# A change to a kernel

A Trainium2 kernel in raw Bass. Each change is traced through the code before it is run; then its result is given, and at the end why.

## The inputs

The reference program's inputs, by name, type and shape:

~~~text
x: float32 [8, 100, 256]
ctx_512: float32 [8, 361, 128]
L0_attn_Wk: float32 [256, 256]
L0_attn_bk: float32 [256]
L0_attn_Wv: float32 [256, 1024]
L0_attn_bv: float32 [1024]
L0_attn_Wf: float32 [1024, 256]
L0_attn_bf: float32 [256]
L0_xattn_Wq: float32 [256, 256]
L0_xattn_bq: float32 [256]
L0_xattn_Wk: float32 [128, 256]
L0_xattn_bk: float32 [256]
L0_xattn_Wv: float32 [128, 256]
L0_xattn_bv: float32 [256]
L0_ffn_W_shared: float32 [256, 256]
L0_ffn_b_shared: float32 [256]
L0_ffn_W_experts: float32 [8, 256, 256]
L0_ffn_b_experts: float32 [8, 256]
L0_ffn_W_router: float32 [8, 256]
L0_ffn_b_router: float32 [8]
L1_attn_w_qkv: float32 [768, 256]
L1_attn_w_proj: float32 [256, 256]
L1_attn_b_proj: float32 [256]
L1_xattn_Wq: float32 [256, 256]
L1_xattn_bq: float32 [256]
L1_xattn_Wk: float32 [128, 256]
L1_xattn_bk: float32 [256]
L1_xattn_Wv: float32 [128, 256]
L1_xattn_bv: float32 [256]
L1_xattn_Wo: float32 [256, 256]
L1_xattn_bo: float32 [256]
L1_ffn_centroids: float32 [8, 256]
L1_ffn_routing_bias: float32 [8]
L1_ffn_Wfc_r: float32 [8, 1024, 256]
L1_ffn_Wproj_r: float32 [8, 256, 1024]
L1_ffn_Wfc_sh: float32 [2, 1024, 256]
L1_ffn_Wproj_sh: float32 [2, 256, 1024]
L2_attn_w_qkv: float32 [256, 768]
L2_attn_b_qkv: float32 [768]
L2_attn_w_proj: float32 [256, 256]
L2_attn_b_proj: float32 [256]
L2_xattn_Wq: float32 [256, 1024]
L2_xattn_Wk: float32 [128, 1024]
L2_xattn_Wv: float32 [128, 1024]
L2_xattn_Wo: float32 [1024, 256]
L2_xattn_bo: float32 [256]
L2_ffn_w1_w: float32 [1024, 256]
L2_ffn_w1_s: float32 [1024]
L2_ffn_w2_w: float32 [1024, 256]
L2_ffn_w2_s: float32 [1024]
L2_ffn_h1_w: float32 [1024, 1024]
L2_ffn_h1_s: float32 [1024]
L2_ffn_h2_w: float32 [1024, 1024]
L2_ffn_h2_s: float32 [1024]
L2_ffn_w3_w: float32 [256, 1024]
L2_ffn_w3_s: float32 [256]
L3_attn_Wq: float32 [256, 256]
L3_attn_Wk: float32 [256, 64]
L3_attn_Wv: float32 [256, 64]
L3_attn_Wo: float32 [256, 256]
L3_xattn_Wq: float32 [256, 256]
L3_xattn_Wkv: float32 [512, 128]
L3_xattn_Wo: float32 [256, 256]
L3_ffn_gru_w_ih: float32 [3072, 256]
L3_ffn_gru_w_hh: float32 [3072, 1024]
L3_ffn_expr_w: float32 [1024, 256]
L3_ffn_ctx_w: float32 [1024, 256]
L3_ffn_ctx_b: float32 [1024]
L3_ffn_gate_w: float32 [8, 512, 256]
L3_ffn_up_w: float32 [8, 512, 256]
L3_ffn_down_w: float32 [8, 256, 512]
L3_ffn_shared_gate_w: float32 [512, 256]
L3_ffn_shared_up_w: float32 [512, 256]
L3_ffn_shared_down_w: float32 [256, 512]
~~~

## The kernel

This version passes the check below. Parts that the changes do not touch are left out, as marked.

~~~python
from contextlib import ExitStack, contextmanager
import numpy as np
import concourse.bass as bass
from concourse import mybir
F32 = mybir.dt.float32
I32 = mybir.dt.int32
ACT = mybir.ActivationFunctionType
ALU = mybir.AluOpType
AX = mybir.AxisListType.X
B, S, D, E = 8, 100, 256, 8
T = B * S
P = 128
C = D // P
NK, KR, KC = 361, 121, 3
NKP = KR * KC
CTX = 128
H = 16
HD = D // H
F1, E1 = 1024, 10
F2 = 1024
# ... lines 21 to 26 stand in the diff
def packing(*items):
# ... lines 28 to 34 left out
WA, WA_N = packing(
# ... lines 36 to 53 left out
AT_FW2 = 27900
AT_PJ3 = 31996
AT_FW = 34300
AT_WORK2 = 38396
AT_W12 = 39304
# ... lines 59 to 70 left out
class Count:
    def __init__(self, eng, sems):
        self.eng, self.sems = eng, sems
        self.before, self.now = dict(d_evac=2, a_evac=2), {}
        self.lap, self.per, self.parity = None, {}, {"d": 0, "a": 0}
    def add(self, key, n=1):
        self.now[key] = self.now.get(key, 0) + n
        return self.now[key]
# ... lines 79 to 86 left out
    def wait(self, key, n):
        self.eng.wait_ge(self.sems[key], self.value(key, n))
# ... lines 89 to 102 left out
        self.now, self.lap, self.per = {}, None, {}
def build(nc, dram, out):
    with ExitStack() as ctx:
        def sb(name, shape):
            return ctx.enter_context(nc.sbuf_tensor(name, shape, F32))
        def scratch(name, shape):
            return nc.dram_tensor(name, shape, F32, kind="Internal").ap()
        X = sb("X", [S, B * D])
        XN = sb("XN", [S, B * D])
        XNT = sb("XNT", [P, C, T])
        const = sb("const_sb", [P, CONST_N])
        arena = sb("arena", [P, ARENA])
# ... lines 115 to 118 left out
        small = sb("small", [S, 16, B, E])
# ... lines 120 to 123 left out
        peaks2 = sb("peaks2", [S, 3, 4, 2])
# ... lines 125 to 132 stand in the diff
            at, n = pack[name]
# ... lines 134 to 140 left out
        ident, ones, ones8 = cst("ident"), cst("ones"), cst("ones8")[0:1, :]
# ... lines 142 to 153 left out
        def block_of(at_, *dims):
            n_ = int(np.prod(dims))
# ... lines 156 to 169 stand in the diff
        pair_y = block_of(AT_PAIRS + 3328, 2, D)
# ... lines 171 to 187 left out
        g0 = 30720
        def gru(n):
            nonlocal g0
            a = arena[:, g0:g0 + n]
            g0 += n
# ... lines 193 to 204 stand in the diff
        xw_out = gru(2 * 3072).rearrange("p (i n) -> p i n", i=2)
        cb = gru(1024)
# ... lines 207 to 222 stand in the diff
            if start is not None:
# ... lines 224 to 293 left out
        assert 7168 <= at - B * NKP and at <= AT_WC, at
        names = (
# ... lines 296 to 309 stand in the diff
        RING = {"d": 4, "a": 6}
        MARK = {}
# ... lines 312 to 318 left out
        def before(table, ph, i, own=0):
# ... lines 320 to 328 left out
        def columns_of(b, n=1):
# ... lines 330 to 341 left out
        EXACT = ((0, 121), (121, 241), (241, 361))
# ... lines 343 to 353 left out
        def _(pe):
# ... lines 355 to 362 left out
            def full(ring, last):
                last.then_inc(sem[ring + "_full"], 1)
                n.add(ring + "_full")
# ... lines 366 to 371 left out
            def tokens(ring, parts, cols, bias=None):
                u, k = open_unit(ring)
                for i, (a, b) in enumerate(parts):
                    last = nc.tensor.matmul(u[0:S, 0:cols], a, b, start=i == 0, stop=bias is None and i == len(parts) - 1)
                if bias is not None:
                    last = nc.tensor.matmul(u[0:S, 0:cols], ones[0:1, 0:S], bias, start=False, stop=True)
                full(ring, last)
                return k
            passed = {}
            def wait(name, value):
                if passed.get(name, 0) < value:
                    pe.wait_ge(sem[name], value)
                    passed[name] = value
# ... lines 385 to 743 left out
            def stream(ph):
                for i in range(-3, items_of(ph) + 2):
                    if i == (-1 if ph == "C" else -3):
                        wait("set_done", 1 + "ABC".index(ph))
                    now, then = kind_of(ph, i), kind_of(ph, i + 1)
                    past, later = kind_of(ph, i - 1), kind_of(ph, i + 2)
# ... lines 750 to 812 left out
            def all_features(ring, parts, half):
                u, k = open_unit(ring)
                for i, (w, x) in enumerate(parts):
                    last = nc.tensor.matmul(u[:, 0:HALF], w, x[:, half * HALF:(half + 1) * HALF],
# ... lines 817 to 825 stand in the diff
                    for kk in range(C):
                        last = nc.tensor.matmul(u[0:S, b * E:(b + 1) * E], XNT[:, kk, b * S:(b + 1) * S], w[:, kk, :],
                                                start=kk == 0, stop=kk == C - 1)
                full("d", last)
# ... lines 830 to 836 left out
            def sort_pairs(stage):
# ... lines 838 to 840 left out
                for b in range(B - 1):
                    later = u[0:S, (b + 1) * E:B * E].rearrange("p (b e) -> p b e", e=E)
# ... lines 843 to 880 left out
            pe.wait_ge(sem["l_shared"], 16)
# ... lines 882 to 885 left out
            pe.wait_ge(sem["l_shared"], 32)
# ... lines 887 to 923 left out
            pe.wait_ge(sem["l_w3"], 32)
            down(h0T, w3, 8)
            pe.wait_ge(sem["l_wc"], 16)
            pe.wait_ge(sem["l_ctxs"], 48)
# ... lines 928 to 942 stand in the diff
            pe.wait_ge(sem["l_cw"], 32)
            pe.wait_ge(sem["zeroed"], 1)
            u, k = open_unit("d")
            for j in range(4):
                for kk in range(C):
                    nc.tensor.matmul(u[32 * j:32 * j + 32, 0:256], mean[:, kk, :], cw[:, kk, 256 * j:256 * j + 256],
                                     start=kk == 0, stop=False, skip_group_check=True)
                last = nc.tensor.matmul(u[32 * j:32 * j + 32, 0:256], ones8, cb[0:1, 256 * j:256 * j + 256],
                                        start=False, stop=True, skip_group_check=True)
# ... lines 952 to 957 stand in the diff
                for ub in blocks:
                    for j in range(4):
                        last = nc.tensor.matmul(banks[32 * j:32 * j + 32, 2 * c + i, 0:384].rearrange("p (g n) -> p g n", g=3),
# ... lines 961 to 963 left out
            pe.wait_ge(sem["l_whh"], 16 * 32)
            with pe.Fori(0, S // 2) as t:
                for i in range(2):
                    pe.wait_ge(sem["h_turned"], 4 * t + 2 * i + 1)
                    gates(i, 0, (0, 1, 2, 3), opens=True)
                    gates(i, 1, (0, 1), opens=True)
                    pe.wait_ge(sem["h_turned"], 4 * t + 2 * i + 2)
# ... lines 971 to 984 stand in the diff
                    u, k = open_unit(ring)
# ... lines 986 to 1004 left out
            pe.wait_ge(sem["l_up%d" % shared_slot], load_of(1, shared_slot))
# ... lines 1006 to 1012 left out
            for t in range(PAIR_TILES + 1):
# ... lines 1014 to 1016 left out
                    ups.append(gated_up(t))
# ... lines 1018 to 1024 stand in the diff
            def take():
                n.next("a_full")
                bank = RING["a"] + n.parity["a"]
                n.parity["a"] ^= 1
                n.add("a_evac")
                return banks[:, bank, :]
            def evac(dst, rows, cols, func=ACT.Copy, scale=1.0):
                nc.scalar.activation(dst, like(dst, take()[0:rows, 0:cols]), func, scale=scale).then_inc(sem["a_evac"], 1)
# ... lines 1033 to 1036 left out
            def evacuate(dst, rows, cols, *key, func=ACT.Copy, bias=0.0, scale=1.0):
                u, evac_ = taken(*key)
                nc.scalar.activation(dst, u[0:rows, 0:cols], func, bias=bias, scale=scale).then_inc(sem[evac_], 1)
            def group_work(ph, i, r):
                qA = mem[ph].get("qA")
                for s, kind in enumerate(KINDS[ph]):
                    for g in range(2):
# ... lines 1044 to 1048 left out
                        if kind == "band" and (at_, r) == (0, 3):
                            u, evac_ = taken(ph, s, g, "v")
                            dst = vS[0:S, 4 * g:4 * g + 4, :].rearrange("p b (j e) -> p b j e", j=4)[:, :, :, 0:HD]
# ... lines 1052 to 1090 left out
            def keys_of(ph, i, c):
                if kind_of(ph, i) == "whole":
                    dst, bias = k1[:, i % 2, c, :], wa("x_bk")[:, c:c + 1]
# ... lines 1094 to 1203 left out
            def turned_all():
                for b in range(B):
                    evac(XNT[:, :, b * S:(b + 1) * S], P, 2 * S)
# ... lines 1207 to 1227 left out
            for f in range(8):
                for half in range(2):
                    if 2 * f + half >= 2:
                        n.wait("d_evac", gated + 2 * f + half - 1)
                    u = take()
                    nc.scalar.activation(silu2[:, half, :], u[:, 0:HALF], ACT.Silu, scale=s2[:, 0, f:f + 1]
                                         ).then_inc(sem["a_evac"], 1)
            for i in range(16):
                dst = h1T if i < 8 else h0T
                for half in range(2):
                    u = take()
                    nc.scalar.activation(dst[:, i % 8, half * HALF:(half + 1) * HALF], u[:, 0:HALF], ACT.Gelu,
# ... lines 1240 to 1253 stand in the diff
                    for c in range(2):
                        k = 2 * i + c + 1
                        us = slice(c * P, (c + 1) * P)
                        act.wait_ge(sem["pre"], 4 * t + k)
                        nc.scalar.activation(rz[:, c, :], pre[:, c, :], ACT.Sigmoid).then_inc(sem["rz_done"], 1)
# ... lines 1259 to 1270 stand in the diff
            gated = n.got("d_evac")
            def gated_features(i):
                u = take()
                if i >= 2:
                    n.wait("d_evac", gated + i - 1 + (1 if i >= 4 else 0))
                nc.scalar.activation(silu3[:, i % 2, :], u[:, 0:HALF], ACT.Silu).then_inc(sem["a_evac"], 1)
            for i in range(2):
                gated_features(i)
            n.wait("gate_d", n.add("gate_d"))
            nc.scalar.activation(small[:, 12, :, 0], small[:, 11, :, 0], ACT.Exp).then_inc(sem["gate_e"], 1)
# ... lines 1281 to 1286 left out
        def _(dve):
            n = Count(dve, sem)
            steps = [0]
            def step(ins):
                steps[0] += 1
                ins.then_inc(sem["v_step"], 1)
                dve.wait_ge(sem["v_step"], steps[0])
            def settle():
                step(nc.vector.memset(idle[:, 0:1], 0.0))
            signals = [1]
            def signal(key, by=1):
                signals[0] += 1
                nc.vector.memset(idle[:, signals[0]:signals[0] + 1], 0.0).then_inc(sem[key], by)
# ... lines 1300 to 1308 left out
            def take():
                n.next("d_full")
                bank = RING["d"] + n.parity["d"]
                n.parity["d"] ^= 1
                n.add("d_evac")
                return banks[:, bank, :]
            def emptied(last):
                last.then_inc(sem["d_evac"], 1)
# ... lines 1317 to 1320 left out
            def evac(dst, rows, cols):
                emptied(nc.vector.tensor_copy(dst, like(dst, take()[0:rows, 0:cols])))
# ... lines 1323 to 1583 left out
            nc.vector.memset(stats[:, :, :], 0.0).then_inc(sem["d_evac"], 2)
            nc.vector.memset(small[:, :, :, :], 0.0).then_inc(sem["a_evac"], 2)
            nc.vector.memset(banks[:, 6:8, 4 * S:416], 0.0).then_inc(sem["psum_set"], 1)
            settle()
            dve.wait_ge(sem["l_x"], 16)
# ... lines 1589 to 1609 left out
            def phase_over():
                signal("phase")
# ... lines 1612 to 1644 left out
            def shared_rows(then=None):
                for b in range(B):
                    xs = X[:, b * D:(b + 1) * D]
                    emptied(nc.vector.tensor_tensor(xs, xs, take()[0:S, 0:D], ALU.add))
                    if then is not None:
                        own()
                        then(b)
                own()
            def pair_tiles(stage):
                def turned(t):
                    dve.wait_ge(sem["xt_full"], stage * PAIR_TILES + t + 1)
                    nc.vector.tensor_copy(pair_xT[:, t % 2].rearrange("p k t -> p (k t)"), banks[:, t % 2, 0:D]).then_inc(sem["xt_evac"], 1)
                turned(0)
                for t in range(PAIR_TILES + 1):
# ... lines 1659 to 1664 left out
                    if t >= 1:
                        k = t - 1
                        u = take()
                        if k >= 2:
# ... lines 1669 to 1675 stand in the diff
                        for b in range(2 * g, 2 * g + 2):
# ... lines 1677 to 1682 stand in the diff
            sort_tables()
            dve.wait_ge(sem["l_rb"], 32)
            u = take()
# ... lines 1686 to 1688 left out
            n.wait("d_evac", n.got("d_evac"))
# ... lines 1690 to 1712 left out
            dve.wait_ge(sem["l_w3"], 32)
# ... lines 1714 to 1721 left out
            phase_over()
            norm_all()
# ... lines 1724 to 1737 stand in the diff
                    own()
                    step(nc.vector.memset(xin[:, :, :, :], 0.0))
# ... lines 1740 to 1796 stand in the diff
            step(nc.vector.tensor_scalar(t(2), dots[:, 0], 1e-12, None, ALU.max))
            step(nc.vector.reciprocal(t(3), t(2)))
            step(nc.vector.tensor_tensor(t(4), dots[:, 0], t(3), ALU.mult))
            step(nc.vector.tensor_scalar(t(4), t(4), 1e-8, None, ALU.max))
            step(nc.vector.tensor_scalar(t(5), dots[:, 1], 1e-8, None, ALU.max))
            step(nc.vector.tensor_tensor(t(4), t(4), t(5), ALU.mult))
            step(nc.vector.reciprocal(t(5), t(4)))
# ... lines 1804 to 1829 stand in the diff
                n.next("a_evac")
                emptied(nc.vector.tensor_tensor(h3[:, i // 2, i % 2 * HALF:i % 2 * HALF + HALF], take()[:, 0:HALF], silu3[:, i % 2, :], ALU.mult))
# ... lines 1832 to 1834 left out
            shares(B)
# ... lines 1836 to 1843 stand in the diff
            def step(ins):
                steps[0] += 1
                ins.then_inc(sem["g_step"], 1)
                pool.wait_ge(sem["g_step"], steps[0])
# ... lines 1848 to 1929 left out
        def _(sp):
            def load(dst, name, s, n=16):
                sp.dma_start(dst, dram[name]).then_inc(sem[s], n)
# ... lines 1933 to 1937 left out
            def row_of(name):
                at_, n_ = WA[name]
# ... lines 1940 to 1960 left out
            for b in range(B):
                _, _, evac_, value = unit_of(("A", "pv", 3 * B + b))
                sp.wait_ge(sem[evac_], value)
                sp.dma_start(turned_rows[b], XNT[:, :, columns_of(b)]).then_inc(sem["o_turn"], 16)
# ... lines 1965 to 1969 left out
            fcs = dram["fc"].rearrange("(e p) n -> e p n", e=E1)
# ... lines 1971 to 1979 stand in the diff
            sp.dma_start(arena[:, 0:WB_USED], dram["WB"][:, 0:WB_USED]).then_inc(sem["l_wb"], 16)
# ... lines 1981 to 1984 left out
            sp.dma_start(mem["B"]["ctx"], ctx_rows).then_inc(sem["l_ctxs"], 16)
            sp.wait_ge(sem["l_wb"], 48)
            sp.dma_start(arena[16:17, WB["wo"][0]:WB["wo"][0] + D], bias_of("r_bo")).then_inc(sem["l_wb"], 16)
            def expert_of(t):
                return sp.value_load(tiles_i[0:1, t:t + 1], min_val=0, max_val=E - 1)
            def load_up(stage, t):
                if t == 1 and stage == 0:
                    sp.wait_ge(sem["a_full"], MARK["shared1_up"])
                if t == shared_slot and stage == 1:
                    sp.wait_ge(sem["d_full"], MARK["shared3_up"])
# ... lines 1995 to 2001 stand in the diff
                    sp.wait_ge(sem["d_full"], MARK["shared1_down"])
# ... lines 2003 to 2009 stand in the diff
                    sp.wait_ge(sem["xt_full"], stage * PAIR_TILES + t - 2)
# ... lines 2011 to 2031 left out
            gus = dram["gu"].rearrange("(e p) n -> e p n", e=E3)
            dns = dram["dn"].rearrange("(e p) n -> e p n", e=E3)
# ... lines 2034 to 2043 left out
                sp.dma_start(mem["C"]["ctx"], ctx_rows).then_inc(sem["l_ctxs"], 16)
# ... lines 2045 to 2056 left out
            for i in range(16):
                if i >= 4:
                    sp.wait_ge(sem["a_evac"], MARK["slots"][i - 4])
# ... lines 2060 to 2062 left out
            sp.wait_ge(sem["phase"], 4)
            load(arena[:, 24576:30720], "wih", "l_gru")
# ... lines 2065 to 2113 stand in the diff
                sp.dma_start(out[4 * g:4 * g + 4].rearrange("b s d -> s b d"), X[:, 4 * g * D:4 * g * D + 4 * D].rearrange("s (b d) -> s b d", b=4)
# ... lines 2115 to 2151 left out
def layouts(a):
# ... lines 2153 to 2195 left out
    return dict(
        const=pack(CONST, CONST_N, constants()), x=a["x"], ctxT=context.reshape(B * CTX, NKP),
        WA=pack(WA, WA_N, wa), WB=pack(WB, WB_N, wb), WC=pack(WC, WC_N, wc),
# ... lines 2199 to 2205 left out
        ew=rows_first(t("expr_w").T), gu=np.concatenate(gate_up, 0),
        dn=stack(list(t("down_w")) + [t("shared_down_w")]))
def kernel(**inputs):
# ... lines 2209 to 2212 left out
    dram = {name: nc.dram_tensor(name, m.shape, F32, kind="ExternalInput").ap() for name, m in arrays.items()}
# ... lines 2214 to 2216 left out
~~~

## The check

Each version is built for the chip and then run in the instruction-level simulator with its race detector on. The run must end, and the outputs must be finite and agree with the reference within bounds. A version can fail by a data race, a semaphore race, a deadlock, NaN or inf, wrong values, a read of memory that it has not written, or a refusal by the build. The simulator fills memory that was never written with NaN and refuses most reads of bytes that still belong to an earlier tile.

## Change 1, to the kernel above

~~~diff
--- before.py
+++ after.py
@@ -21,6 +21,9 @@
 F3, E3 = 512, 9
 G, ED = 1024, 128
 HALF = T // 2
+LAP = 10
+LAPS = S // LAP
+ROWS = LAP * B
 TILES = -(-T // P)
 EPS = 1e-5
 MASKED = -1e30
@@ -125,8 +128,10 @@
         rbias = sb("rbias", [S, E])
         banks = ctx.enter_context(nc.psum_tensor("banks", [P, 8, 512], F32))
         turned = scratch("turned", (B, D * S))
-        history = scratch("history", (B, S, G))
-        xw = scratch("xw", (T, 3 * G))
+        history = scratch("history", (S, B, G))
+        xw = scratch("xw", ((S + 2) * B, 3 * G))
+        shown = scratch("shown", (T, G))
+        score_rows = scratch("score_rows", (T, E))
         pair_rows = scratch("pair_rows", (PAIR_TILES * P, D))
         pair_outs = scratch("pair_outs", (PAIR_TILES * P, D))
         def cut(pack, base, name, *dims):
@@ -156,14 +161,15 @@
             names_ = "abc"[:len(dims)]
             a = arena[:, at_:at_ + n_]
             return a if len(dims) == 1 else a.rearrange("p (%s) -> p %s" % (" ".join(names_), " ".join(names_)), **dict(zip(names_[:-1], dims)))
-        up_at = (AT_W12, AT_FW, AT_FW2)
-        down_at = (AT_W12 + 2048, AT_FW + 2048, AT_PJ3)
-        up_w = [block_of(a_, 2, 1024) for a_ in up_at]
-        gate_up_w = [block_of(a_, 2, 2, 512) for a_ in up_at]
-        held_down = block_of(AT_PJ3 + 1024, 4, D)
+        up_at = ((AT_W12, AT_FW, AT_FW2), (0, 3072, 6144))
+        down_at = ((AT_W12 + 2048, AT_FW + 2048, AT_PJ3), (2048, 5120, 8192))
+        held_at = 9216
+        up_w = [block_of(a_, 2, 1024) for a_ in up_at[0]]
+        gate_up_w = [block_of(a_, 2, 2, 512) for a_ in up_at[1]]
+        held_down = block_of(held_at, 4, D)
         shared_slot = PAIR_TILES % 3
-        small_down_w = [block_of(a_, 4, D) for a_ in down_at]
-        down_w = [block_of(a_, 8, D) for a_ in down_at]
+        down_w = [block_of(a_, 8, D) for a_ in down_at[0]]
+        small_down_w = [block_of(a_, 4, D) for a_ in down_at[1]]
         pair_x = block_of(AT_PAIRS, 3, D)
         pair_xT = block_of(AT_PAIRS + 768, 2, C, P)
         pair_h = block_of(AT_PAIRS + 1280, 2, 8, P)
@@ -193,12 +199,15 @@
             return a
         h = gru(512).rearrange("p (i n) -> p i n", i=2)
         hT = gru(512).rearrange("p (i n) -> p i n", i=2)
+        pre_at = g0
         pre = gru(512).rearrange("p (c n) -> p c n", c=2)
         rz = gru(512).rearrange("p (c n) -> p c n", c=2)
         omz = gru(256)
         zh = gru(256)
         cand = gru(256)
         t1 = gru(256)
+        pre_on = arena[:, pre_at:g0]
+        assert g0 - pre_at == 2048
         mean = gru(64).rearrange("p (k q) -> p k q", k=2)
         warm = gru(8)
         xin = gru(2 * 768).rearrange("p (i g n) -> p i g n", i=2, g=3)
@@ -207,16 +216,17 @@
         assert g0 <= ARENA, g0
         cw = xw_out[:, 1, 0:2048].rearrange("p (k g) -> p k g", k=2)
         wih_flat = arena[:, 24576:30720].rearrange("p (k n) -> p k n", k=2)
-        ew = arena[:, 0:2048].rearrange("p (k g) -> p k g", k=2)
-        R = arena[0:S, 2048:2048 + 2 * G].rearrange("p (i g) -> p i g", i=2)
-        ex = arena[0:S, 4096:4096 + G]
-        prod = arena[0:S, 5120:5120 + G]
-        dots = arena[0:S, 6144:6144 + 3 * B * E].rearrange("p (q b e) -> p q b e", q=3, b=B)
-        gram = arena[0:S, 6400:6400 + 512].rearrange("p (b q) -> p b q", b=B)
-        gsq = arena[0:S, 6912:6912 + 512].rearrange("p (b q) -> p b q", b=B)
-        pen = arena[0:S, 7424:7424 + 16]
-        h3 = arena[:, 8192:8192 + 3200].rearrange("p (f t) -> p f t", f=4)
-        silu3 = arena[:, 12288:12288 + 800].rearrange("p (r t) -> p r t", r=2)
+        ew = pre_on.rearrange("p (k g) -> p k g", k=2)
+        seen = arena[0:ROWS, 24576:25600]
+        expr = arena[0:ROWS, 25600:26624]
+        prod = arena[0:ROWS, 26624:28672].rearrange("p (i g) -> p i g", i=2)
+        gram = arena[0:ROWS, 28672:29312].rearrange("p (c q) -> p c q", c=LAPS)
+        gsq = arena[0:ROWS, 29312:29952].rearrange("p (c q) -> p c q", c=LAPS)
+        dots = arena[0:ROWS, 29952:30192].rearrange("p (q c e) -> p q c e", q=3, c=LAPS)
+        pen = arena[0:S, 30192:30208]
+        tabs = arena[0:ROWS, 14300:15260].rearrange("p (i c e) -> p i c e", i=12, c=LAPS)
+        h3 = arena[:, 10240:13440].rearrange("p (f t) -> p f t", f=4)
+        silu3 = arena[:, 13440:14240].rearrange("p (r t) -> p r t", r=2)
         at = 0
         def room(n, start=None):
             nonlocal at
@@ -296,14 +306,14 @@
             "d_full", "d_evac", "a_full", "a_evac",
             "xn", "root_in", "root_out", "gate_d", "gate_e", "turn0", "turn1", "v_step", "a_step", "silu", "phase", "raw",
             "gates0", "gates1", "pre", "rz_done", "n_in", "n_done", "h_new", "h_turned", "xw0", "xw1", "l_x0", "l_x1", "l_whh",
-            "pen_in", "R_used", "zeroed",
+            "pen_in", "seen_used", "expr_used", "scored", "zeroed",
             "m_full0", "m_full1", "m_evac0", "m_evac1", "sc_full", "sc_free", "t_full", "t_masked", "t_free", "t_free_d", "ln", "known", "rotated", "set_open", "set_done", "y_set", "psum_set", "g_step", "peaks", "scaled", "divided", "gelu", "gates_ready", "doubled",
             "l_ctxs", "l_wo", "l_wa0", "l_small",
             "picked", "placed", "tiles_known", "zero_set", "xt_full", "xt_evac", "y_ready",
             "l_zero", "l_sorted", "l_held", "l_up0", "l_up1", "l_up2", "l_down0", "l_down1", "l_down2", "l_shared",
             "l_px0", "l_px1", "l_px2", "l_py0", "l_py1", "l_back0", "l_back1", "l_back2", "l_back3",
             "l_const", "l_x", "l_wa", "l_wb", "l_wc", "l_rb", "l_w2", "l_s0", "l_s1",
-            "l_s2", "l_s3", "l_w3", "l_gru", "l_cw", "l_h0", "l_h1", "l_gu", "l_dn", "l_ew", "l_R0", "l_R1",
+            "l_s2", "l_s3", "l_w3", "l_gru", "l_cw", "l_h0", "l_h1", "l_gu", "l_dn", "l_ew", "l_seen", "l_expr", "l_pad", "l_score",
             "o_turn", "l_out")
         sem = {name: ctx.enter_context(nc.semaphore(name)) for name in names}
         block = ctx.enter_context(nc.Block())
@@ -817,9 +827,9 @@
                                             start=i == 0, stop=i == len(parts) - 1)
                 full(ring, last)
                 return k
-            def down(hid, w, chunks):
+            def down(hid, w, chunks, of=columns_of):
                 for b in range(B):
-                    tokens("d", [(hid[:, f, b * S:(b + 1) * S], w[:, f, :]) for f in range(chunks)], D)
+                    tokens("d", [(hid[:, f, of(b)], w[:, f, :]) for f in range(chunks)], D)
             def router_rows(w):
                 u, _ = open_unit("d")
                 for b in range(B):
@@ -928,15 +938,16 @@
             pe.wait_ge(sem["l_wo"], 16 * 24)
             stream("C")
             turn_all()
-            def input_gates(i):
+            def token_products(i, w, units):
                 rows = min(P, T - i * P)
-                for q in range(6):
+                for q in range(units):
                     ring = "ad"[q % 2]
                     u, k = open_unit(ring)
                     for kk in range(C):
-                        last = nc.tensor.matmul(u[0:rows, :], XNT[:, kk, i * P:i * P + rows], wih_flat[:, kk, 512 * q:512 * q + 512],
-                                                start=kk == 0, stop=kk == C - 1)
+                        last = nc.tensor.matmul(u[0:rows, :], XNT[:, kk, i * P:i * P + rows], w[:, kk, 512 * q:512 * q + 512], start=kk == 0, stop=kk == C - 1)
                     full(ring, last)
+            def input_gates(i):
+                token_products(i, wih_flat, 6)
             MARK["xw"] = {key: n.value(key, n.got(key)) for key in ("d_evac", "a_evac")}
             pe.wait_ge(sem["l_gru"], 16)
             input_gates(0)
@@ -952,6 +963,9 @@
             full("d", last)
             for i in range(1, TILES):
                 input_gates(i)
+            pe.wait_ge(sem["l_ew"], 16)
+            for i in range(TILES):
+                token_products(i, ew, 2)
             evacuated("a")
             evacuated("d")
             def gates(i, c, blocks, opens=False):
@@ -971,14 +985,9 @@
                     gates(i, 0, (4, 5, 6, 7)).then_inc(sem["gates0"], 1)
                     gates(i, 1, (2, 3))
                     gates(i, 1, (4, 5, 6, 7)).then_inc(sem["gates1"], 1)
-            pe.wait_ge(sem["l_ew"], 16)
-            pe.wait_ge(sem["h_turned"], 2 * S + 2)
-            for b in range(B):
-                for j in range(2):
-                    tokens("a", [(XNT[:, kk, b * S:(b + 1) * S], ew[:, kk, 512 * j:512 * j + 512]) for kk in range(C)], 512)
             pe.wait_ge(sem["pen_in"], 1)
             u, k = open_unit("d")
-            full("d", nc.tensor.matmul(u[0:S, 0:1], ones[0:S, 0:S], pen[:, 8:9], start=True, stop=True))
+            full("d", nc.tensor.matmul(u[0:ROWS, 0:1], ones[0:ROWS, 0:ROWS], pen[0:ROWS, 8:9], start=True, stop=True))
             def gated_up(t):
                 pairs_ready(1, t)
                 for u_, ring in enumerate("ad"):
@@ -1018,7 +1027,7 @@
                 if t >= 1:
                     gated_down(t - 1, ups[t - 1])
             pe.wait_ge(sem["l_held"], 16)
-            down(h3, held_down, 4)
+            down(h3, held_down, 4, of=lambda b: slice(b, T, B))
         @block.scalar
         def _(act):
             n = Count(act, sem)
@@ -1240,14 +1249,15 @@
                                          scale=s2[:, 2 + i // 8, i % 8:i % 8 + 1]).then_inc(sem["a_evac"], 1)
             n.add("d_evac", 16 + 8)
             stream("C")
-            turned_all()
-            for i in range(TILES):
-                rows = min(P, T - i * P)
-                for q in (0, 2, 4):
-                    if i >= 2 and q == 0:
-                        act.wait_ge(sem["xw%d" % (i % 2)], 16 * (i // 2))
+            for b in range(B):
+                evac(XNT[:, :, b:T:B], P, 2 * S)
+            for i in range(2 * TILES):
+                rows = min(P, T - i % TILES * P)
+                if i >= 2:
+                    act.wait_ge(sem["xw%d" % (i % 2)], 16 * (i // 2))
+                for q in (0, 2, 4) if i < TILES else (0,):
                     evac(xw_out[0:rows, i % 2, 512 * q:512 * q + 512], rows, 512)
-            n.add("d_evac", 1 + 3 * TILES)
+            n.add("d_evac", 1 + 4 * TILES)
             nc.scalar.preload_act_table(ACT.Sigmoid)
             with act.Fori(0, S // 2) as t:
                 for i in range(2):
@@ -1259,12 +1269,7 @@
                         nc.scalar.activation(omz[:, us], pre[:, c, P:2 * P], ACT.Sigmoid, scale=-1.0)
                         act.wait_ge(sem["n_in"], 4 * t + k)
                         nc.scalar.activation(cand[:, us], t1[:, us], ACT.Tanh).then_inc(sem["n_done"], 1)
-            for b in range(B):
-                if b:
-                    act.wait_ge(sem["R_used"], b)
-                for j in range(2):
-                    evac(ex[:, 512 * j:512 * j + 512], S, 512)
-            for i, norms in enumerate((dots[:, 0:2], small[:, 7])):
+            for i, norms in enumerate((dots[:, 0:2], tabs[:, 7])):
                 act.wait_ge(sem["root_in"], i + 1)
                 nc.scalar.activation(norms, norms, ACT.Sqrt).then_inc(sem["root_out"], 1)
             n.add("d_evac")
@@ -1669,7 +1674,7 @@
                             dve.wait_ge(sem["l_py%d" % (k % 2)], rows_of(stage, k - 2, 2))
                         emptied(nc.vector.tensor_copy(pair_y[:, k % 2], u[:, 0:D]))
                         signal("y_ready")
-            def pairs_back(stage):
+            def pairs_back(stage, then=lambda g: None):
                 for g in range(4):
                     dve.wait_ge(sem["l_back%d" % g], 64 * stage + 64)
                     for k in range(2):
@@ -1677,6 +1682,7 @@
                             xs = X[:, b * D:(b + 1) * D]
                             last = nc.vector.scalar_tensor_tensor(xs, pair_back[:, b, k, :], small[:, 5 + 2 * k, b, 0:1], xs, ALU.mult, ALU.add)
                         step(last)
+                    then(g)
             phase_over()
             norm_all()
             step(nc.vector.tensor_tensor(X[:, :], X[:, :], XN[:, :], ALU.add))
@@ -1724,14 +1730,14 @@
             step(nc.vector.memset(mean[:, :, :], 0.0))
             n.wait("a_evac", n.got("a_evac"))
             for kk in range(C):
-                last = nc.vector.tensor_reduce(mean[:, kk, 0:B], XNT[:, kk, :].rearrange("p (b s) -> p b s", b=B), AX, ALU.add)
+                last = nc.vector.tensor_reduce(mean[:, kk, 0:B], XNT[:, kk, :].rearrange("p (s b) -> p b s", b=B), AX, ALU.add)
             step(last)
             nc.vector.tensor_scalar(mean[:, :, :], mean[:, :, :], 1.0 / S, None, ALU.mult).then_inc(sem["zeroed"], 1)
-            for i in range(TILES):
-                rows = min(P, T - i * P)
-                for q in (1, 3, 5):
-                    if i >= 2 and q == 1:
-                        dve.wait_ge(sem["xw%d" % (i % 2)], 16 * (i // 2))
+            for i in range(2 * TILES):
+                rows = min(P, T - i % TILES * P)
+                if i >= 2:
+                    dve.wait_ge(sem["xw%d" % (i % 2)], 16 * (i // 2))
+                for q in (1, 3, 5) if i < TILES else (1,):
                     evac(xw_out[0:rows, i % 2, 512 * q:512 * q + 512], rows, 512)
                 if i == 0:
                     emptied(nc.vector.tensor_copy(h[:, 1, :], take()[:, 0:256]))
@@ -1740,57 +1746,84 @@
                     signal("h_new", 2)
                     for j in range(2):
                         signal("l_h%d" % j, 64)
-            n.add("a_evac", 3 * TILES)
+            n.add("a_evac", 4 * TILES)
             for c in range(2):
                 nc.vector.transpose(hT[:, 1, c * P:(c + 1) * P], h[:, 1, c * P:(c + 1) * P]).then_inc(sem["h_turned"], 1)
             dve.sem_clear(sem["v_step"])
             steps[0] = 0
-            with dve.Fori(0, S // 2) as t:
-                for i in range(2):
-                    for c in range(2):
-                        k = 2 * i + c + 1
-                        us = slice(c * P, (c + 1) * P)
-                        hn = banks[:, 2 * c + i, 2 * P:3 * P]
-                        dve.wait_ge(sem["gates%d" % c], 2 * t + i + 1)
-                        if c == 0:
-                            dve.wait_ge(sem["l_x%d" % i], 64 * t + 64)
-                        nc.vector.tensor_tensor(pre[:, c, :].rearrange("p (g n) -> p g n", g=2),
-                                                banks[:, 2 * c + i, 0:2 * P].rearrange("p (g n) -> p g n", g=2),
-                                                xin[:, i, 0:2, us], ALU.add).then_inc(sem["pre"], 1)
-                        dve.wait_ge(sem["rz_done"], 4 * t + k)
-                        step(nc.vector.tensor_tensor(t1[:, us], rz[:, c, 0:P], hn, ALU.mult))
-                        nc.vector.tensor_tensor(t1[:, us], t1[:, us], xin[:, i, 2, us], ALU.add).then_inc(sem["n_in"], 1)
-                        step(nc.vector.tensor_tensor(zh[:, us], rz[:, c, P:2 * P], h[:, 1 - i, us], ALU.mult))
-                        dve.wait_ge(sem["n_done"], 4 * t + k)
-                        step(nc.vector.tensor_tensor(cand[:, us], cand[:, us], omz[:, us], ALU.mult))
-                        if c == 0:
-                            dve.wait_ge(sem["l_h%d" % i], 64 * t + 64)
-                        nc.vector.tensor_tensor(h[:, i, us], cand[:, us], zh[:, us], ALU.add).then_inc(sem["h_new"], 1)
-                        dve.wait_ge(sem["h_new"], 4 * t + k + 2)
-                        nc.vector.transpose(hT[:, i, us], h[:, i, us]).then_inc(sem["h_turned"], 1)
+            def step_of(i, at_):
+                for c in range(2):
+                    k = 2 * i + c + 1
+                    us = slice(c * P, (c + 1) * P)
+                    hn = banks[:, 2 * c + i, 2 * P:3 * P]
+                    dve.wait_ge(sem["gates%d" % c], at_(2, i + 1))
+                    if c == 0:
+                        dve.wait_ge(sem["l_x%d" % i], at_(64, 64))
+                    nc.vector.tensor_tensor(pre[:, c, :].rearrange("p (g n) -> p g n", g=2),
+                                            banks[:, 2 * c + i, 0:2 * P].rearrange("p (g n) -> p g n", g=2),
+                                            xin[:, i, 0:2, us], ALU.add).then_inc(sem["pre"], 1)
+                    dve.wait_ge(sem["rz_done"], at_(4, k))
+                    step(nc.vector.tensor_tensor(t1[:, us], rz[:, c, 0:P], hn, ALU.mult))
+                    nc.vector.tensor_tensor(t1[:, us], t1[:, us], xin[:, i, 2, us], ALU.add).then_inc(sem["n_in"], 1)
+                    step(nc.vector.tensor_tensor(zh[:, us], rz[:, c, P:2 * P], h[:, 1 - i, us], ALU.mult))
+                    dve.wait_ge(sem["n_done"], at_(4, k))
+                    step(nc.vector.tensor_tensor(cand[:, us], cand[:, us], omz[:, us], ALU.mult))
+                    if c == 0:
+                        dve.wait_ge(sem["l_h%d" % i], at_(64, 64))
+                    nc.vector.tensor_tensor(h[:, i, us], cand[:, us], zh[:, us], ALU.add).then_inc(sem["h_new"], 1)
+                    dve.wait_ge(sem["h_new"], at_(4, k + 2))
+                    nc.vector.transpose(hT[:, i, us], h[:, i, us]).then_inc(sem["h_turned"], 1)
+            def settled():
                 settle()
                 dve.sem_clear(sem["v_step"])
                 steps[0] = 0
             eight = lambda a: a.rearrange("p (e d) -> p e d", d=ED)
-            dve.wait_ge(sem["h_turned"], 2 * S + 2)
+            def dots_of(k, chunk):
+                into = prod[:, k % 2, :]
+                if k < 3:
+                    x, y = ((expr, expr), (expr, seen), (seen, seen))[k]
+                    last = nc.vector.tensor_tensor(into, x, y, ALU.mult)
+                    if k == 1:
+                        last.then_inc(sem["expr_used"], 1)
+                        settle()
+                    else:
+                        step(last)
+                    dst = dots[:, (1, 2, 0)[k], chunk, :]
+                    m = E
+                else:
+                    s_ = k - 2
+                    m = E - s_
+                    step(nc.vector.tensor_tensor(into[:, 0:m * ED], seen[:, 0:m * ED], seen[:, s_ * ED:], ALU.mult))
+                    dst = gram[:, chunk, s_:s_ + (m - 1) * (E + 1) + 1:E + 1]
+                last = nc.vector.tensor_reduce(dst, into[:, 0:m * ED].rearrange("p (o e d) -> p o e d", o=1, d=ED), AX, ALU.add)
+                if k == 9:
+                    last.then_inc(sem["seen_used"], 1)
+            signal("seen_used")
+            with dve.Fori(0, LAP // 2) as t:
+                for i in range(2):
+                    step_of(i, lambda a, b_: a * t + b_)
+                settled()
+            with dve.Fori(1, LAPS) as lap:
+                for k in range(LAP):
+                    step_of(k % 2, lambda a, b_: (a * LAP // 2) * lap + (a * (k // 2) + b_))
+                    if k == 0:
+                        dve.wait_ge(sem["l_expr"], 16 * lap)
+                    if k == 1:
+                        dve.wait_ge(sem["l_seen"], 16 * lap)
+                    dots_of(k, bass.ds(lap - 1, 1))
+                settled()
+            dve.wait_ge(sem["l_expr"], 16 * LAPS)
+            dve.wait_ge(sem["l_seen"], 16 * LAPS)
+            for k in range(LAP):
+                dots_of(k, slice(LAPS - 1, LAPS))
             sort_tables()
-            for b in range(B):
-                dve.wait_ge(sem["l_R%d" % (b % 2)], 16 * (b // 2 + 1))
-                rb = R[:, b % 2, :]
-                step(nc.vector.tensor_tensor(prod, rb, rb, ALU.mult))
-                step(nc.vector.tensor_reduce(dots[:, 0, b, :], eight(prod), AX, ALU.add))
-                for s_ in range(1, E):
-                    m = E - s_
-                    step(nc.vector.tensor_tensor(prod[:, 0:m * ED], rb[:, 0:m * ED], rb[:, s_ * ED:], ALU.mult))
-                    step(nc.vector.tensor_reduce(gram[:, b, s_:s_ + (m - 1) * (E + 1) + 1:E + 1], eight(prod[:, 0:m * ED]), AX, ALU.add))
-                    step(nc.vector.tensor_copy(gram[:, b, E * s_:E * s_ + (m - 1) * (E + 1) + 1:E + 1], gram[:, b, s_:s_ + (m - 1) * (E + 1) + 1:E + 1]))
-                n.wait("a_evac", n.add("a_evac", 2))
-                step(nc.vector.tensor_tensor(prod, ex, ex, ALU.mult))
-                step(nc.vector.tensor_reduce(dots[:, 1, b, :], eight(prod), AX, ALU.add))
-                nc.vector.tensor_tensor(prod, ex, rb, ALU.mult).then_inc(sem["R_used"], 1)
-                dve.wait_ge(sem["R_used"], b + 1)
-                step(nc.vector.tensor_reduce(dots[:, 2, b, :], eight(prod), AX, ALU.add))
-            t = lambda i: small[:, i]
+            dve.wait_ge(sem["seen_used"], LAPS + 1)
+            for s_ in range(1, E):
+                m = E - s_
+                last = nc.vector.tensor_copy(gram[:, :, E * s_:E * s_ + (m - 1) * (E + 1) + 1:E + 1],
+                                             gram[:, :, s_:s_ + (m - 1) * (E + 1) + 1:E + 1])
+            step(last)
+            t = lambda i: tabs[:, i]
             step(nc.vector.tensor_copy(gram[:, :, 0:E * E:E + 1], dots[:, 0]))
             signal("root_in")
             dve.wait_ge(sem["root_out"], 1)
@@ -1804,26 +1837,26 @@
             step(nc.vector.tensor_tensor(t(6), dots[:, 2], t(3), ALU.mult))
             step(nc.vector.tensor_tensor(t(6), t(6), t(5), ALU.mult))
             step(nc.vector.tensor_scalar(t(6), t(6), -1.0, 1.0, ALU.mult, ALU.add))
-            for b in range(B):
-                gb = gram[:, b, :].rearrange("p (e f) -> p e f", e=E)
-                step(nc.vector.tensor_tensor(gb, gb, t(3)[:, b, :].unsqueeze(2).to_broadcast([S, E, E]), ALU.mult))
-                step(nc.vector.tensor_tensor(gb, gb, t(3)[:, b, :].unsqueeze(1).to_broadcast([S, E, E]), ALU.mult))
+            g4 = gram.rearrange("p c (e f) -> p c e f", e=E)
+            step(nc.vector.tensor_tensor(g4, g4, t(3).unsqueeze(3).to_broadcast([ROWS, LAPS, E, E]), ALU.mult))
+            step(nc.vector.tensor_tensor(g4, g4, t(3).unsqueeze(2).to_broadcast([ROWS, LAPS, E, E]), ALU.mult))
             step(nc.vector.tensor_scalar(gram[:, :, 0:E * E:E + 1], gram[:, :, 0:E * E:E + 1], -1.0, None, ALU.add))
             step(nc.vector.tensor_tensor(gsq, gram, gram, ALU.mult))
-            g3 = gsq.rearrange("p b (e f) -> p (b e) f", e=E)
-            t7 = t(7).rearrange("p b e -> p (b e)")
+            g3 = gsq.rearrange("p c (e f) -> p (c e) f", e=E)
+            t7 = t(7).rearrange("p c e -> p (c e)")
             nc.vector.tensor_reduce(t7, g3, AX, ALU.add).then_inc(sem["root_in"], 1)
             dve.wait_ge(sem["root_out"], 2)
             step(nc.vector.tensor_scalar(t(7), t(7), 1e-12, None, ALU.max))
             step(nc.vector.reciprocal(t(7), t(7)))
-            gr = gram.rearrange("p b (e f) -> p (b e) f", e=E)
-            step(nc.vector.tensor_tensor(gr, gr, t7.unsqueeze(2).to_broadcast([S, B * E, E]), ALU.mult))
+            gr = gram.rearrange("p c (e f) -> p (c e) f", e=E)
+            step(nc.vector.tensor_tensor(gr, gr, t7.unsqueeze(2).to_broadcast([ROWS, LAPS * E, E]), ALU.mult))
             step(nc.vector.tensor_tensor(gsq, gram, gram, ALU.mult))
-            nc.vector.tensor_reduce(pen[:, 8:9], gsq.rearrange("p b q -> p (b q)"), AX, ALU.add).then_inc(sem["pen_in"], 1)
-            emptied(nc.vector.tensor_scalar(pen[:, 9:10], take()[0:S, 0:1], 1.0 / T, 1.0, ALU.mult, ALU.add))
+            nc.vector.tensor_reduce(pen[0:ROWS, 8:9], gsq.rearrange("p c q -> p (c q)"), AX, ALU.add).then_inc(sem["pen_in"], 1)
+            emptied(nc.vector.tensor_scalar(pen[0:ROWS, 9:10], take()[0:ROWS, 0:1], 1.0 / T, 1.0, ALU.mult, ALU.add))
             own()
-            step(nc.vector.tensor_scalar(t(0), t(6), pen[:, 9:10], None, ALU.mult))
-            step(nc.vector.tensor_copy(t(1), t(0)))
+            nc.vector.tensor_scalar(t(0), t(6), pen[0:ROWS, 9:10], None, ALU.mult).then_inc(sem["scored"], 1)
+            dve.wait_ge(sem["l_score"], 32)
+            step(nc.vector.tensor_copy(small[:, 1], small[:, 0]))
             pick_two(B, small[:, 0], small[:, 1])
             pairs_chosen()
             def gated_features(i):
@@ -1836,8 +1869,8 @@
             for i in range(2, 8):
                 gated_features(i)
             pair_tiles(1)
-            pairs_back(1)
-            shared_rows(lambda b: phase_over() if b % 4 == 3 else None)
+            shared_rows()
+            pairs_back(1, lambda g: phase_over() if g % 2 else None)
         @block.gpsimd
         def _(pool):
             steps = [0]
@@ -1971,9 +2004,9 @@
             pjs = dram["pj"].rearrange("(e p) n -> e p n", e=E1)
             words = lambda at_, n_: arena[:, at_:at_ + n_]
             sp.wait_ge(sem["phase"], 1)
-            sp.dma_start(words(up_at[1], 2048), fcs[E]).then_inc(sem["l_shared"], 16)
+            sp.dma_start(words(up_at[0][1], 2048), fcs[E]).then_inc(sem["l_shared"], 16)
             sp.wait_ge(sem["l_shared"], 16)
-            sp.dma_start(words(down_at[1], 2048), pjs[E]).then_inc(sem["l_shared"], 16)
+            sp.dma_start(words(down_at[0][1], 2048), pjs[E]).then_inc(sem["l_shared"], 16)
             sp.wait_ge(sem["zero_set"], 1)
             sp.dma_start(pair_rows.rearrange("(t p) d -> p t d", p=P), pair_y[:, 0].unsqueeze(1).to_broadcast([P, PAIR_TILES, D])
                          ).then_inc(sem["l_zero"], 16)
@@ -1995,7 +2028,7 @@
                 if t >= 3:
                     sp.wait_ge(sem["da"[stage == 0] + "_full"], MARK["up%d" % stage][t - 3])
                 experts = (fcs, gus)[stage]
-                sp.dma_start(words(up_at[t % 3], 2048), experts[bass.ds(expert_of(t), 1)].rearrange("o p n -> (o p) n")
+                sp.dma_start(words(up_at[stage][t % 3], 2048), experts[bass.ds(expert_of(t), 1)].rearrange("o p n -> (o p) n")
                              if t < PAIR_TILES else experts[E + 1]).then_inc(sem["l_up%d" % (t % 3)], 16)
             def load_down(stage, t):
                 if t == 1 and stage == 0:
@@ -2003,7 +2036,7 @@
                 if t >= 3:
                     sp.wait_ge(sem["d_full"], MARK["down%d" % stage][t - 3])
                 experts, n_ = ((pjs, 2048), (dns, 1024))[stage]
-                sp.dma_start(words(down_at[t % 3], n_), experts[bass.ds(expert_of(t), 1)].rearrange("o p n -> (o p) n")
+                sp.dma_start(words(down_at[stage][t % 3], n_), experts[bass.ds(expert_of(t), 1)].rearrange("o p n -> (o p) n")
                              if t < PAIR_TILES else experts[E + 1]).then_inc(sem["l_down%d" % (t % 3)], 16)
             def load_rows(stage, t):
                 if t >= 3:
@@ -2065,49 +2098,74 @@
             load(xw_out[:, 1, 0:2048], "ctx_w", "l_cw")
             load(cb[0:1, :], "ctx_b", "l_cw")
             whh_rows = dram["whh"].rearrange("(v q) (j c n) -> v q j c n", v=4, c=2, n=3072)
-            for j in range(4):
-                for c in range(2):
-                    for v in range(4):
-                        ub = 4 * c + v
-                        sp.dma_start(arena[32 * j:32 * j + 32, 3072 * ub:3072 * ub + 3072], whh_rows[v, :, j, c, :]
-                                     ).then_inc(sem["l_whh"], 16)
-            for i in range(TILES):
-                rows = min(P, T - i * P)
-                sp.wait_ge(sem["a_evac"], MARK["xw"]["a_evac"] + 3 * i + 3)
-                sp.wait_ge(sem["d_evac"], MARK["xw"]["d_evac"] + 3 * i + 3 + (i > 0))
-                sp.dma_start(xw[i * P:i * P + rows, :], xw_out[0:rows, i % 2, :]).then_inc(sem["xw%d" % (i % 2)], 16)
-            sp.wait_ge(sem["xw0"], 16 * 4)
-            sp.wait_ge(sem["xw1"], 16 * 3)
-            by_group = history.rearrange("b s (j u) -> s j b u", j=4)
-            x_rows = xw.rearrange("(b s) (j g u) -> s j b g u", b=B, j=4, g=3)
+            parts = [(j, c, v) for j in range(4) for c in range(2) for v in range(4)]
+            def load_whh(some):
+                for j, c, v in some:
+                    ub = 4 * c + v
+                    sp.dma_start(arena[32 * j:32 * j + 32, 3072 * ub:3072 * ub + 3072], whh_rows[v, :, j, c, :]).then_inc(sem["l_whh"], 16)
+            by_group = history.rearrange("s b (j u) -> s j b u", j=4)
+            x_rows = xw.rearrange("(s b) (j g u) -> s j b g u", b=B, j=4, g=3)
+            def load_x(row, i):
+                for j in range(4):
+                    src_ = x_rows[bass.ds(row, 1), j].rearrange("o b g u -> (o b) g u")
+                    sp.dma_start(xin[32 * j:32 * j + B, i], src_).then_inc(sem["l_x%d" % i], 16)
+            def store_h(row, i):
+                for j in range(4):
+                    sp.dma_start(by_group[bass.ds(row, 1), j].rearrange("o b u -> (o b) u"), h[32 * j:32 * j + B, i, :]
+                                 ).then_inc(sem["l_h%d" % i], 16)
+            seen_rows = history.rearrange("(c s) b g -> c (s b) g", s=LAP)
+            expr_rows = shown.rearrange("(c p) g -> c p g", p=ROWS)
+            load_whh(parts[0:8])
+            for i in range(2 * TILES):
+                rows = min(P, T - i % TILES * P)
+                later = i - TILES + 1
+                sp.wait_ge(sem["a_evac"], MARK["xw"]["a_evac"] + (3 * i + 3 if later <= 0 else 3 * TILES + later))
+                sp.wait_ge(sem["d_evac"], MARK["xw"]["d_evac"] + (3 * i + 3 if later <= 0 else 3 * TILES + later) + (i > 0))
+                if later <= 0:
+                    sp.dma_start(xw[i * P:i * P + rows, :], xw_out[0:rows, i % 2, :]).then_inc(sem["xw%d" % (i % 2)], 16)
+                    load_whh(parts[8 + 4 * i:12 + 4 * i])
+                else:
+                    at_ = (i - TILES) * P
+                    sp.dma_start(shown[at_:at_ + rows, :], xw_out[0:rows, i % 2, 0:G]).then_inc(sem["xw%d" % (i % 2)], 16)
+                if i == 0:
+                    sp.dma_start(xw[T:T + 2 * B, :], xw_out[0:2 * B, 0, :]).then_inc(sem["l_pad"], 16)
+                    sp.wait_ge(sem["l_pad"], 16)
+                    load(pre_on, "ew", "l_ew")
+                if i == 3:
+                    for k in range(2):
+                        load_x(k, k)
+            sp.wait_ge(sem["xw0"], 16 * TILES)
+            sp.wait_ge(sem["xw1"], 16 * TILES)
+            sp.dma_start(expr, expr_rows[0]).then_inc(sem["l_expr"], 16)
+            def transfers_of(row, i, at_):
+                sp.wait_ge(sem["n_in"], at_(4, 2 * i + 2))
+                load_x(row + 2, i)
+                sp.wait_ge(sem["h_new"], at_(4, 2 * i + 4))
+                store_h(row, i)
+            with sp.Fori(0, LAP // 2) as t:
+                for i in range(2):
+                    transfers_of(2 * t + i, i, lambda a, b_: a * t + b_)
+            with sp.Fori(1, LAPS) as lap:
+                for i in range(2):
+                    sp.wait_ge(sem["l_h%d" % i], 64 * LAP // 2 * lap + 64)
+                sp.wait_ge(sem["seen_used"], lap)
+                sp.dma_start(seen, seen_rows[bass.ds(lap - 1, 1)].rearrange("o p g -> (o p) g")).then_inc(sem["l_seen"], 16)
+                for k in range(LAP):
+                    transfers_of(LAP * lap + k, k % 2, lambda a, b_: (a * LAP // 2) * lap + (a * (k // 2) + b_))
+                    if k == LAP // 2:
+                        sp.wait_ge(sem["expr_used"], lap)
+                        sp.dma_start(expr, expr_rows[bass.ds(lap, 1)].rearrange("o p g -> (o p) g")).then_inc(sem["l_expr"], 16)
             for i in range(2):
-                for j in range(4):
-                    sp.dma_start(xin[32 * j:32 * j + B, i], x_rows[i, j]).then_inc(sem["l_x%d" % i], 16)
-            with sp.Fori(0, S // 2 - 1) as t:
-                for i in range(2):
-                    sp.wait_ge(sem["n_in"], 4 * t + 2 * i + 2)
-                    for j in range(4):
-                        sp.dma_start(xin[32 * j:32 * j + B, i], x_rows[bass.ds(2 * t + 2 + i, 1), j].rearrange("o b g u -> (o b) g u")
-                                     ).then_inc(sem["l_x%d" % i], 16)
-                    sp.wait_ge(sem["h_new"], 4 * t + 2 * i + 4)
-                    for j in range(4):
-                        sp.dma_start(by_group[bass.ds(2 * t + i, 1), j].rearrange("o b u -> (o b) u"), h[32 * j:32 * j + B, i, :]
-                                     ).then_inc(sem["l_h%d" % i], 16)
-            for i in range(2):
-                sp.wait_ge(sem["h_new"], 2 * S - 2 + 2 * i + 2)
-                for j in range(4):
-                    sp.dma_start(by_group[S - 2 + i, j], h[32 * j:32 * j + B, i, :]).then_inc(sem["l_h%d" % i], 16)
+                sp.wait_ge(sem["l_h%d" % i], 64 * (S // 2 + 1))
+            sp.wait_ge(sem["seen_used"], LAPS)
+            sp.dma_start(seen, seen_rows[LAPS - 1]).then_inc(sem["l_seen"], 16)
             sp.wait_ge(sem["h_turned"], 2 * S + 2)
-            load(arena[:, 0:2048], "ew", "l_ew")
-            sp.wait_ge(sem["l_h0"], 64 * (S // 2 + 1))
-            sp.wait_ge(sem["l_h1"], 64 * (S // 2 + 1))
-            for b in range(B):
-                if b >= 2:
-                    sp.wait_ge(sem["R_used"], b - 1)
-                sp.dma_start(R[:, b % 2, :], history[b]).then_inc(sem["l_R%d" % (b % 2)], 16)
-                if b == 1:
-                    sp.dma_start(words(up_at[shared_slot], 2048), gus[E]).then_inc(sem["l_up%d" % shared_slot], 16)
-                    sp.dma_start(words(AT_PJ3 + 1024, 1024), dns[E]).then_inc(sem["l_held"], 16)
+            sp.dma_start(words(up_at[1][shared_slot], 2048), gus[E]).then_inc(sem["l_up%d" % shared_slot], 16)
+            sp.dma_start(words(held_at, 1024), dns[E]).then_inc(sem["l_held"], 16)
+            sp.wait_ge(sem["scored"], 1)
+            sp.dma_start(score_rows.rearrange("(c p) e -> p c e", p=ROWS), tabs[:, 0]).then_inc(sem["l_score"], 16)
+            sp.wait_ge(sem["l_score"], 16)
+            sp.dma_start(small[:, 0], score_rows.rearrange("(s b) e -> s b e", b=B)).then_inc(sem["l_score"], 16)
             tile_transfers(1, PAIR_TILES - 1)
             for g in range(2):
                 sp.wait_ge(sem["phase"], 5 + g)
~~~

### Trace

1. The hunks in order.
- Constants `LAP=10`, `LAPS=10`, `ROWS=80`.
- DRAM: `history` becomes (S,B,G), `xw` gains 16 rows, and `shown` and `score_rows` are new.
- Stage-1 weights move to arena 0, 3072 and 6144, and `held_down` to 9216.
- `pre_on` names the 2048 words of `pre, rz, omz, zh, cand, t1`, and `ew` lies on it.
- `seen`, `expr`, `prod`, `gram`, `gsq`, `dots`, `pen` go to 24576..30208. `tabs`, `h3`, `silu3` are placed at 10240..15260.
- Semaphores: `seen_used, expr_used, scored, l_seen, l_expr, l_pad, l_score` are added.
- PE: `down` takes `of`, `token_products` serves both wih and ew, and the late ew matmuls are removed.
- ACT: columns are written `b:T:B`, with 14 evacuation turns, and the `ex` evacuation is removed.
- DVE: `step_of`, `dots_of`, laps, and tables on 80 partitions. `shared_rows` now comes before `pairs_back`.
- SP: whh loads are split, with a pad DMA, an early ew load, lap transfers and a score round trip.

2. Token order. ACT writes `XNT[:, :, b:T:B]`, so column s*8+b holds token (b,s). `x_rows` splits `(s b)`, `mean` uses `"p (s b) -> p b s"`, `expr_rows` uses `(c p)` with p=80, and `seen_rows` uses `(s b)` with s=10. For chunk 0, row 8s+b agrees in both. `down(h3, ...)` takes `slice(b, T, B)`, which is the same order. Closed.

3. Evacuation turns. TILES is 7, so i runs 0..13 and each slot gets 7 DMAs. The final waits `16 * TILES` = 112 agree. Turn 7 (slot 1) waits `xw1` >= 48, supplied by turns 1, 3 and 5. ACT empties 3 units for each of turns 0..6 and one for each of 7..13, hence `n.add("a_evac", 4 * TILES)` = 28 on the DVE side. SP waits for 3*7+later, with later = 1 at i=7. Whh parts: 8 first, then 4 at each of i=0..5, which is 32; at i=6 the slice is empty. The counts close.

4. The early ew load onto `pre_on`. Does DVE overwrite ew while PE reads it? PE calls `evacuated("a")` and `evacuated("d")` after the ew products and before the recurrence. DVE's first write of `pre` waits `gates0`. Closed for the reuse.

5. The pad. At i == 0, SP issues `xw[0:128] <- xw_out[0:128, 0, :]` with `xw0` += 16, then four whh loads. Next comes `sp.dma_start(xw[T:T + 2 * B, :], xw_out[0:2 * B, 0, :]).then_inc(sem["l_pad"], 16)`. This DMA reads partitions 0..15 of slot 0, all 3072 columns. Every word has been written, since both evac waits for turn 0 precede it. Who next writes slot 0?

6. Turn 2 does. ACT runs `act.wait_ge(sem["xw%d" % (i % 2)], 16 * (i // 2))`, which is `xw0` >= 16, and then `evac(xw_out[0:rows, 0, 0:512], ...)`. DVE does the same for columns 512.. with the same wait. The 16 in `xw0` comes only from the first DMA of turn 0. The pad DMA increments `l_pad`, and its only waiter is `sp.wait_ge(sem["l_pad"], 16)` on SP.

7. Does another chain carry SP's pad wait to ACT before turn 2? Turn 1 has no slot wait (`if i >= 2`), so neither evacuator needs anything SP issues after the pad. PE's tile 1 and tile 2 need free ring units, which ACT and DVE free. The wait `pe.wait_ge(sem["l_ew"], 16)`, which would follow the pad, stands after all seven `input_gates`. `l_cw` is issued earlier. The first chain that covers the pad is turn 3, whose `xw1` >= 16 comes from a DMA issued after the pad wait. That is one turn too late for turn 2.

8. Does queue order help? The pad DMA is issued after the xw DMA, so `xw0` reaching 16 proves only the earlier one. The Trainium skill's DMA page says only a DMA's full completion count shows that its data has landed, and that nothing orders DMAs across the 16 engines. Besides, four 32-partition whh loads are queued between the two. So ACT and DVE may write `xw_out[0:16, 0, :]` while the pad is read. The pad's values are never used in a step, since rows S and S+1 only fill `xin` after the last steps, but the bytes are still accessed without an order.

9. First xin loads at i == 3. SP has waited for the evacuations of turn 2, which themselves followed `xw0` >= 16. Rows 0..15 of `xw` have therefore landed. Closed by that transitivity, which the pad lacks.

10. Laps, SP against DVE. `signal("seen_used")` gives 1. Lap 1 waits `seen_used` >= 1, `l_h0` and `l_h1` >= 320+64 = 384. That is the seed 64 plus five stores of 64, so ten history rows have landed. DVE waits `l_expr` >= 16 and `l_seen` >= 16. In lap 5 the values are 5 and 1664, and DVE waits 80 on both loads. In lap 9 SP waits `expr_used` >= 9 at k=5 and loads chunk 9, so `l_expr` = 160. The tail waits `seen_used` >= 10 and then loads the last `seen`; DVE waits 160 and reaches `seen_used` 11. No cycle between the two: every wait of DVE in lap n for SP's loads and stores is met by SP work needing only DVE work before it.

11. Step waits. `(a * LAP // 2) * lap + a*(k//2) + b_` with a=4 gives 20*lap + 4*(k//2) + b_, equal to 4t for t = 5*lap + k//2. With a=64 it is 320*lap, which agrees. `load_x(row + 2)` at row 99 reads row 101, inside the 102 groups, and SP has waited for `l_pad`.

12. Tables. For k=3..9, s_ is 1..7; at s_=7, m=1 and the slice is 7:8:9. `dst` [80,1,m] matches the reduction. `prod` alternates halves. `tabs` lies in the whh region, first written after DVE has passed the last `gates1`. The small-to-DRAM score trip waits `scored`, then `l_score` 16, then DVE waits 32. Closed. Stage-1 weights load only after `h_turned` 2S+2. The placement of AT_PAIRS against the last `xin` loads is left out.

13. Weighing. Counts, laps and token order hold. The pad DMA's read of `xw_out` slot 0 is ordered with nothing before ACT's and DVE's turn-2 writes, on every schedule. It comes before the recurrence, so it is met first. The forecast is a data race in SBUF.

Verdict before the run: it fails with a data race (chance of passing: 17 in 100).

### Result

The version failed with a data race.

~~~text
RaceCondition: Single-core race (core 0)
WRITE(arena) without proper synchronization with prior op READ(arena) that updates l_pad to 16, but this WRITE only waited on l_pad >= 0. The prior op is SDMA packets on HWDGE queue of SP (qSPDynamicHW) engines 0,1,2,3,4,5,6,7,8,9,10,11,12,13,14,15 (#187 on engine 0).
Prior Instruction I-16998 :  SP DMACopy out=[dt.float32@xw_set+2457600:[[3072, 16], [1, 3072]]] in=[dt.float32@arena_set+35400:[[43400, 16], [1, 3072]]] queue=qSPDynamicHW mode=Copy oob_is_err=True cce_op=AluOpType.bypass single_packet=False ant_dge_precooked=True  update:S[l_pad]+=16
Current Instruction I-10847 : ACT Activation wait:S[a_full]>=151 out=[dt.float32@arena_set+35400:[[43400, 128], [1, 512]]] in=[dt.float32@banks_set+3072:[[4096, 128], [1, 512]], 0, 1, 0] func=ActivationFunctionType.Copy  update:S[a_evac]++1
~~~

## Trying a fix

Steps 5 to 8 found it: ACT's Activation at `arena` offset 35400, slot 0 of `xw_out`, knows only `l_pad` >= 0 while the pad copy I-16998 reads there. `xw0` must also certify the pad, so the pad and its wait go before the first `xw0` copy.

~~~diff
--- before.py
+++ after.py
@@ -2122,4 +2122,7 @@
                 sp.wait_ge(sem["a_evac"], MARK["xw"]["a_evac"] + (3 * i + 3 if later <= 0 else 3 * TILES + later))
                 sp.wait_ge(sem["d_evac"], MARK["xw"]["d_evac"] + (3 * i + 3 if later <= 0 else 3 * TILES + later) + (i > 0))
+                if i == 0:
+                    sp.dma_start(xw[T:T + 2 * B, :], xw_out[0:2 * B, 0, :]).then_inc(sem["l_pad"], 16)
+                    sp.wait_ge(sem["l_pad"], 16)
                 if later <= 0:
                     sp.dma_start(xw[i * P:i * P + rows, :], xw_out[0:rows, i % 2, :]).then_inc(sem["xw%d" % (i % 2)], 16)
@@ -2129,6 +2132,4 @@
                     sp.dma_start(shown[at_:at_ + rows, :], xw_out[0:rows, i % 2, 0:G]).then_inc(sem["xw%d" % (i % 2)], 16)
                 if i == 0:
-                    sp.dma_start(xw[T:T + 2 * B, :], xw_out[0:2 * B, 0, :]).then_inc(sem["l_pad"], 16)
-                    sp.wait_ge(sem["l_pad"], 16)
                     load(pre_on, "ew", "l_ew")
                 if i == 3:
~~~

SP issues the `xw0` copy only after `l_pad` reaches 16, so the wait of ACT and DVE for `xw0` >= 16 now follows the pad's read too. No count changes, and SP waits on its own copy, so no cycle arises. The remaining risk is a fault that the race hid, in the laps or in `sort_tables`, whose placement is left out and which no longer follows a wait for `h_turned`. Chance of passing: 72 in 100.

The patched version failed with a semaphore race.

~~~text
SemaphoreRace: The program ends on core 0 but no engine of the core is ordered after these semaphore increments. Wait for each on core 0 before the program ends (a plain Pool drain also waits for Pool's own DMAs):
  semaphore $126 l_x0: SP (I-17586) (incremented it to 3216), SP (I-17591) (incremented it to 3232), SP (I-17596) (incremented it to 3248), SP (I-17601) (incremented it to 3264)
  semaphore $127 l_x1: SP (I-17632) (incremented it to 3216), SP (I-17637) (incremented it to 3232), SP (I-17642) (incremented it to 3248), SP (I-17647) (incremented it to 3264)
~~~

### A second try, on top of the first

The data race of the first try is gone; a fault that it hid now shows. The message names the last four increments of `l_x0` and `l_x1`, to 3216, 3232, 3248 and 3264. Each of 100 steps calls `load_x(row + 2, i)`, so each slot gets the first load and 50 more, four copies of 16 each: 64 * 51 = 3264. DVE waits for 64t + 64 with t at most 49, which is 3200. Rows 100 and 101 are loaded for no step, so nobody waits for their eight copies; the kernel before the change stopped its loop at `S // 2 - 1`. A repair must supply an ordered wait for 3264 on both semaphores. SP already waits there for the last `l_h` counts, with the same bound, and that place keeps the uniform laps.

~~~diff
--- before.py
+++ after.py
@@ -2159,4 +2159,5 @@
             for i in range(2):
                 sp.wait_ge(sem["l_h%d" % i], 64 * (S // 2 + 1))
+                sp.wait_ge(sem["l_x%d" % i], 64 * (S // 2 + 1))
             sp.wait_ge(sem["seen_used"], LAPS)
             sp.dma_start(seen, seen_rows[LAPS - 1]).then_inc(sem["l_seen"], 16)
~~~

Both waits equal the full totals, 64 * 51 = 3264, and SP has issued every counted copy before it reaches them, so they end and cover all eight increments. They also order the stray `xin` writes before the later loads. The message lists only these two semaphores and comes from the end of the program, so the race checks on the way likely held. What remains is the comparison of values, with the new token order and tables. Chance of passing: 88 in 100.

The patched version passed the check.

The passing check bears out both repairs; the patched version was not run on a chip. For the check the patch cures both faults rather than quieting it. It adds order: the first `xw` copy and the four whh loads of turn 0 now wait for the pad, and the last `seen` load waits for `xin` rows that no step reads. The first hunk alone did not pass. The "must" in each try says too much: ACT and DVE could wait for `l_pad` themselves, and a loop that does not load rows 100 and 101 would need neither the pad nor the last `l_x` waits (not run).

## Why change 1 failed

Two rules decide the case. The Trainium skill's DMA page gives the first: a DMA's full count shows that its own data has landed; the count of a DMA issued earlier shows nothing about it. The earlier kernel had one DMA reading each slot per `xw` turn, counted on the semaphore both evacuators waited for. That the ACT instruction is turn 2, q = 0, is likely; turn 4 comes after turn 3, whose `xw1` wait already covered the pad.

The second is the check's rule at the end: some engine must be ordered after each DMA's increment before the program ends. The earlier loop, with the two first loads, loaded rows 0 to 99 only, 50 per slot, so DVE's last wait for `l_x0` and for `l_x1`, 3200, counted them all.

A chip could let the slot accesses overlap, but only the unused rows S and S+1 would change. By the code the pair is harmless there, and, as far as the printed lines show, so are the uncounted last loads.

On a chip. Only the checker objects to this; by the code and the pages no harm to the result on a chip follows (not run).

The trace in hindsight. The forecast was right about the first fault, but incomplete. Steps 5 to 8 decided it: the pad read, the turn-2 wait on `xw0`, the absence of a chain before turn 3, and the skill's completion rule. Recounted: the pad target starts at 800 * 3072 = 2457600, as in the message.

The second fault was missed. Step 11 checks that `load_x(row + 2)` stays inside the 102 groups, but nowhere are the loads of rows 100 and 101 matched with a final wait. So step 13's "Counts, laps and token order hold" is false for the counts of `l_x0` and `l_x1`.

Step 8 has false words: "rows S and S+1 only fill `xin` after the last steps". Row S is issued once step S-2 has raised `n_in`, so step S-1 may still be running; it fills the other slot, and the result is unharmed. Step 12 says "The small-to-DRAM score trip"; the source is `tabs[:, 0]`, and `small[:, 0]` is the destination of the second DMA. Its order still closes.

Step 12's question about the last `xin` loads rested on left-out placement. In the patched version SP waits for those loads before it issues the stage-1 loads, and the check passed.

To carry over. When a change adds a second DMA that reads a reused staging slot, check that the slot's next write is ordered after that DMA's read too, and not only after the first reader's. Its own semaphore, a chain of waits, or the count of a later DMA on the same rings can give that order. When a loop loads ahead past its last step, check that something waits for the surplus loads before the program ends.
